# A change to a kernel

A Trainium2 kernel in raw Bass. Each change is traced through the code before it is run; then its result is given, and at the end why.

## The inputs

From the reference program:

~~~python
kernel_name = 'mk_perceiver_d4_seqx_r4_dc8f76'
~~~

The reference program's inputs, by name, type and shape:

~~~text
x: float32 [32, 64, 256]
ctx_1024: float32 [32, 256, 256]
mask_Bx1x1xS2_fk0: float32 [32, 1, 1, 256]
L0_xattn_Wq: float32 [256, 256]
L0_xattn_bq: float32 [256]
L0_xattn_Wk: float32 [256, 256]
L0_xattn_bk: float32 [256]
L0_xattn_Wv: float32 [256, 256]
L0_xattn_bv: float32 [256]
L0_xattn_Wo: float32 [256, 256]
L0_xattn_bo: float32 [256]
L0_attn_gamma: float32 [256]
L0_attn_beta: float32 [256]
L0_attn_Wqkv: float32 [256, 768]
L0_attn_Wout: float32 [256, 256]
L0_ffn_gW1: float32 [256, 256]
L0_ffn_gb1: float32 [256]
L0_ffn_gW2: float32 [8, 256]
L0_ffn_gb2: float32 [8]
L0_ffn_eW1: float32 [8, 1024, 256]
L0_ffn_eb1: float32 [8, 1024]
L0_ffn_eW2: float32 [8, 256, 1024]
L0_ffn_eb2: float32 [8, 256]
L1_xattn_ln_l_w: float32 [256]
L1_xattn_ln_l_b: float32 [256]
L1_xattn_ln_c_w: float32 [256]
L1_xattn_ln_c_b: float32 [256]
L1_xattn_Wq: float32 [256, 1024]
L1_xattn_Wkv: float32 [256, 2048]
L1_xattn_Wo: float32 [1024, 256]
L1_xattn_bo: float32 [256]
L1_attn_wq: float32 [256, 256]
L1_attn_wk: float32 [256, 256]
L1_attn_wv: float32 [256, 256]
L1_attn_wo: float32 [256, 256]
L1_attn_gn_w: float32 [256]
L1_attn_gn_b: float32 [256]
L1_ffn_Wg: float32 [256, 8]
L1_ffn_W_in: float32 [8, 256, 1024]
L1_ffn_W_out: float32 [8, 512, 256]
L2_attn_Wqkv: float32 [768, 256]
L2_attn_bqkv: float32 [768]
L2_attn_Wo: float32 [256, 256]
L2_attn_bo: float32 [256]
L2_attn_wq: float32 [16]
L2_attn_wk: float32 [16]
L2_ffn_tile_sigs: float32 [8, 32]
L2_ffn_W: float32 [8, 256, 256]
L2_ffn_b: float32 [8, 256]
L3_xattn_Wq: float32 [256, 256]
L3_xattn_bq: float32 [256]
L3_xattn_Wk: float32 [256, 256]
L3_xattn_bk: float32 [256]
L3_xattn_Wv: float32 [256, 256]
L3_xattn_bv: float32 [256]
L3_xattn_Wo: float32 [256, 256]
L3_xattn_bo: float32 [256]
L3_attn_W_zf: float32 [256, 128]
L3_attn_b_zf: float32 [128]
L3_attn_W_hf: float32 [256, 128]
L3_attn_b_hf: float32 [128]
L3_attn_W_zs: float32 [256, 128]
L3_attn_b_zs: float32 [128]
L3_attn_W_hs: float32 [256, 128]
L3_attn_b_hs: float32 [128]
L3_attn_W_g: float32 [256, 256]
L3_attn_b_g: float32 [256]
L3_ffn_w_gate: int32 [768, 256]
L3_ffn_w_up: int32 [768, 256]
L3_ffn_w_down: int32 [256, 768]
~~~

## The kernel

This version passes the check below. Parts that the changes do not touch are left out, as marked.

~~~python
import math
from contextlib import ExitStack, contextmanager
import concourse.bass as bass
from concourse import mybir
ALU = mybir.AluOpType
ACT = mybir.ActivationFunctionType
F32 = mybir.dt.float32
I32 = mybir.dt.int32
R32 = mybir.dt.float32r
AX_X = mybir.AxisListType.X
P = 128
BATCH = 32
SEQ = 64
DIM = 256
KC = DIM // P
TOKENS = BATCH * SEQ
TILES = TOKENS // P
# ... lines 18 to 32 left out
        def sb(name, shape, dt=F32):
            return ctx.enter_context(nc.sbuf_tensor(unique(name), shape, dt))
        def ps(name, shape, dt=F32):
            return ctx.enter_context(nc.psum_tensor(unique(name), shape, dt))
        def sem(name):
            s = nc.alloc_semaphore(unique(name))
            sems.append(s)
            return s
# ... lines 41 to 47 left out
    def __init__(self, eng, sem, base=0):
        self.eng, self.sem, self.base, self.n = eng, sem, base, 0
# ... lines 50 to 54 left out
    nc.tensor.matmul(dst, lhs[0], rhs[1], start=start, stop=False)
    nc.tensor.matmul(dst, lhs[1], rhs[0], start=False, stop=False)
    return nc.tensor.matmul(dst, lhs[0], rhs[0], start=False, stop=stop)
def keep_busy(nc, dst, operand, n):
    for _ in range(n):
        nc.tensor.matmul(dst, operand, operand, start=True, stop=True)
# ... lines 61 to 70 left out
        def sb(name, shape, dt=F32):
            return ctx.enter_context(nc.sbuf_tensor(unique(name), shape, dt))
        sems = []
        def sem(name):
            s = nc.alloc_semaphore(unique(name))
            sems.append(s)
            return s
# ... lines 78 to 83 left out
        self.s_w, self.s_b = sem("pj_w_loaded"), sem("pj_bias_loaded")
# ... lines 85 to 88 left out
class CrossWeights:
    NCT = 4
    def __init__(self, sb, sem, d, ctxT, wkv=None, bk=None, bv=None, ctx=None, wo=None, bo=None):
# ... lines 92 to 136 left out
    def prepare(self, pool):
        for u in range(2):
            pool.memset(self.V[u][:, :, :, :, :], 0.0).then_inc(self.s_set, 1)
        if self.OWN:
# ... lines 141 to 151 left out
            pool.tensor_copy(self.BVS[:, :, :], self.BV[:, :].unsqueeze(2).broadcast_to([P, KC, P])).then_inc(self.s_const, 1)
# ... lines 153 to 156 left out
class ClippedWeights:
    GB = 4
# ... lines 159 to 191 left out
    def prepare(self, pool):
# ... lines 193 to 218 left out
    def scales(self, dve, g):
# ... lines 220 to 222 left out
        if g >= 2:
            dve.wait_ge(self.s_norm, (g - 1) * self.GB)
# ... lines 225 to 227 left out
    def normalise(self, pool, b):
        g, t = b // self.GB, (b % self.GB) * 2
# ... lines 230 to 254 left out
        sp.dma_start(self.W1[:, :, :], rows_to_sbuf(d["L0_ffn_gW1T"])).then_inc(self.s_w, 16)
        sp.dma_start(self.B1[:, :], d["L0_ffn_gb1_col"]).then_inc(self.s_w, 16)
        sp.dma_start(self.W2S[:, :, :], rows_to_sbuf(d["L0_ffn_gW2T"])).then_inc(self.s_w, 16)
        sp.dma_start(self.B2S[:, :], row(d["L0_ffn_gb2"])).then_inc(self.s_w, 16)
class PositionWeights:
    E, DFF = 8, 1024
    def __init__(self, sb, sem, d):
# ... lines 262 to 270 stand in the diff
                "e p o -> p e o")).then_inc(self.s_w1, 16)
    def load2(self, sp, ob):
        sp.dma_start(self.W2N[:, :, :], self.d["L0_ffn_eW2T"][:, ob * P:(ob + 1) * P, :].rearrange("e p d -> p e d")).then_inc(self.s_w2, 16)
# ... lines 274 to 282 stand in the diff
            last = pool.tensor_copy(self.W1R[:, c, :, :], self.W1N[:, c, :, :].rearrange("p e o -> p o e"))
        last.then_inc(self.s_r1, 1)
    def reorder2(self, pool, ob):
        pool.wait_ge(self.s_w2, 16 * (ob + 1))
        pool.tensor_copy(self.W2R[:, :, :], self.W2N[:, :, :].rearrange("p e d -> p d e")).then_inc(self.s_r2, 1)
    def prepare(self, pool):
        self.reorder1(pool, 0)
# ... lines 290 to 310 left out
class HeadWeights:
# ... lines 312 to 322 left out
    def prepare(self, pool, c):
# ... lines 324 to 338 left out
    E = 8
# ... lines 340 to 357 left out
class QuantisedWeights:
# ... lines 359 to 371 left out
    def prepare(self, pool):
        for n, (src, dst) in enumerate(((self.WI[0], self.W[0]), (self.WI[1], self.W[1]), (self.WDI, self.WD))):
            pool.wait_ge(self.s_w[n], 16)
            pool.tensor_scalar(dst[:, :, :], src[:, :, :], 1.0 / 127.0, None, ALU.mult).then_inc(self.s_f, 1)
class ExpertWeights:
    E, F = 8, 512
    CAP = -(-2 * TOKENS * 5 // (8 * 4))
    def __init__(self, nc, sb, sem, d):
        self.d = d
        E, F, QT = self.E, self.F, self.CAP // P
        self.WG, self.OR, self.BE = sb("rt_w", [P, KC, E]), sb("rt_order", [P, E]), sb("rt_before", [P, P])
        self.BASE, self.SPARE = sb("rt_queue_starts", [P, E]), sb("rt_spare_rows", [P, 2 * TILES])
        self.G = sb("re_gate", [P, 2 * TILES])
# ... lines 385 to 390 left out
        self.xrows = nc.dram_tensor("expert_inputs", (TOKENS, DIM), F32, kind="Internal").ap()
        self.results = nc.dram_tensor("choice_results", (2 * TILES * P + self.E * self.CAP, DIM), F32, kind="Internal").ap()
# ... lines 393 to 408 left out
    def gather(self, pool, e):
        QT = self.CAP // P
# ... lines 411 to 420 left out
class GroupNorm:
# ... lines 422 to 424 left out
    def __init__(self, sb, sem, X, XNT, ident, ST, twice=False, affine=None, residual=False):
        self.X, self.XNT, self.ident, self.ST = X, XNT, ident, ST
# ... lines 427 to 432 left out
        self.shift, self.gain, self.back = sb("gn_shift", [P, TILES]), sb("gn_gain", [P, TILES]), sb("gn_back", [P, TILES])
# ... lines 434 to 437 left out
        self.s_n, self.s_back, self.s_f, self.s_out = sem("rows_normed"), sem("norm_added_back"), sem("norm_flipped"), sem("norm_stored")
# ... lines 439 to 456 left out
    def refine(self, eng, g):
        t = slice(g * self.GROUP, (g + 1) * self.GROUP)
        half, root, step, mean = self.half[:, t, :], self.root[:, t, :], self.step[:, t, :], self.MV[:, t, 0]
        shift, gain, back = self.shift[:, t], self.gain[:, t], self.back[:, t]
# ... lines 461 to 489 left out
        dst = dst.rearrange("p (c k n) -> p c k n", c=KC, k=2)
# ... lines 491 to 506 left out
def layernorm_transposed(nc, X, XNT, ident, ST, twice=False, affine=None, residual=False, rows=None, by_position=False, fresh=False,
                         loads=(), prepare=None, logits=None):
    NU = TILES // 2
    with stage(nc) as (sb, ps, sem):
# ... lines 511 to 524 left out
        with nc.Block() as block:
# ... lines 526 to 591 left out
            def _(act):
# ... lines 593 to 604 left out
                for u in range(NU):
                    act.wait_ge(s_flip, u + 1)
                    cols = slice(2 * u * P, (2 * u + 2) * P)
                    got = flip[u % 4][:, :, :, :]
# ... lines 609 to 618 left out
def project_transposed(nc, XNT, dst, held, chunks, aside=None):
    TC = 512
    NT = TOKENS // TC
    with stage(nc) as (sb, ps, sem):
        W, B, s_w, s_b = held.W, held.B, held.s_w, held.s_b
# ... lines 624 to 629 left out
        jobs = [(t, m) for t in range(NT) for m in range(chunks)]
# ... lines 631 to 705 left out
def cross_attention(nc, X, ST, QT, ident, ones, held, norm, mask=None, loads=(), ahead=None):
    OWN = held.OWN
    NB = BATCH
    WAYS = 4 if OWN else 2
    GR, NR = KC, 4
    FILLS = []
# ... lines 712 to 718 left out
    PLACE = {f: n for n, f in enumerate(FILLS)}
    with stage(nc) as (sb, ps, sem):
# ... lines 721 to 731 left out
        AT = [sb("ca_attendedT", [P, GR, P]) for _ in range(2)]
# ... lines 733 to 761 left out
        s_rb, s_ri, s_rt, s_o, s_at = sem("inv_sums_spread"), sem("inv_sums_ready"), sem("inv_sumsT_ready"), sem("attended"), sem("attendedT_ready")
        NW = 16 * (6 if OWN else 2)
        with nc.Block() as block:
# ... lines 765 to 845 left out
            def _(pe):
                def claim(f):
                    pe.wait_ge(s_empty, PLACE[f])
# ... lines 849 to 1014 left out
            def _(dve):
# ... lines 1016 to 1036 left out
                def attended(b):
                    dve.wait_ge(s_o, b + 1)
                    at = AT[b // 2 % 2][:, :, (b % 2) * SEQ:(b % 2 + 1) * SEQ]
# ... lines 1040 to 1087 left out
def clipped_cross_attention(nc, X, ST, XNT, QT, ident, ones, held, clip):
    NB, M, D = BATCH, 8, 64
    INNER = HEADS * D
    GB = 4
# ... lines 1092 to 1094 left out
    FILLS = [("K", 0, k) for k in range(4)]
# ... lines 1096 to 1099 left out
    PLACE = {f: n for n, f in enumerate(FILLS)}
# ... lines 1101 to 1106 left out
    with stage(nc) as (sb, ps, sem):
# ... lines 1108 to 1133 left out
        s_o, s_rd, s_at = sem("attended"), sem("inv_sums_ready"), sem("attended_scaled")
# ... lines 1135 to 1139 left out
        with nc.Block() as block:
# ... lines 1141 to 1175 left out
            def _(pe):
                def claim(f):
                    if turn(f) > 1:
                        pe.wait_ge(s_empty[bank(f)], turn(f) - 1)
                    return psA[bank(f)]
# ... lines 1181 to 1210 left out
                def scores(b, k):
# ... lines 1212 to 1221 left out
                    for m in range(M):
                        for j in range(2):
                            for h in range(2):
                                half, at = slice(h * D, (h + 1) * D), k * P + j * 64
# ... lines 1226 to 1392 left out
def linear_attention(nc, X, ST, XNT, ident, held, norm):
# ... lines 1394 to 1396 left out
    with stage(nc) as (sb, ps, sem):
# ... lines 1398 to 1406 left out
        A = sb("la_attended", [P, DIM])
        AT = sb("la_attendedT", [P, KC, P])
# ... lines 1409 to 1415 left out
        s_m, s_kv, s_o, s_d, s_a = sem("kv_summed"), sem("kv_ready"), sem("out_ready"), sem("dve_step"), sem("attended_ready")
        s_at, s_atc, s_y, s_x = sem("attended_flipped"), sem("attendedT_ready"), sem("out_projected"), sem("x_updated")
        with nc.Block() as block:
# ... lines 1419 to 1425 left out
            def _(pe):
# ... lines 1427 to 1446 left out
                def attend(i):
# ... lines 1448 to 1453 left out
                    last.then_inc(s_o, 1)
# ... lines 1455 to 1492 left out
            def _(act):
                def take(i):
                    if not is_first(i):
                        act.wait_ge(s_p, i)
                    nc.scalar.copy(XS[:, :, :], XNT[:, :, bass.ds(i * P, P)]).then_inc(s_xs, 1)
# ... lines 1498 to 1500 left out
                def result(i):
                    act.wait_ge(s_at, i + 1)
                    nc.scalar.copy(AT[:, :, :].rearrange("p a b -> p (a b)"), psT[:, 0:DIM]).then_inc(s_atc, 1)
# ... lines 1504 to 1522 left out
            def _(dve):
# ... lines 1524 to 1543 left out
                def divide(i):
                    link = Chain(dve, s_d, i * 2)
                    dve.wait_ge(s_o, i + 1)
# ... lines 1547 to 1549 left out
                    for g in range(2):
                        last = nc.vector.tensor_tensor(A[:, g * P:(g + 1) * P].rearrange("p (h d) -> p h d", h=8),
                                                       O[:, g, 0:P].rearrange("p (h d) -> p h d", h=8),
                                                       rden[:, g, :].unsqueeze(2).broadcast_to([P, 8, 16]), ALU.mult)
                    last.then_inc(s_a, 1)
                def update(i):
                    dve.wait_ge(s_y, i + 1)
                    x = X[:, bass.ds(i, 1), :]
                    nc.vector.tensor_tensor(x, psY[:, 0:DIM].unsqueeze(1), x, ALU.add).then_inc(s_x, 1)
# ... lines 1559 to 1571 left out
                dve.wait_ge(norm.s_back, TILES // 2)
                with dve.Fori(1, LAST) as i:
                    body(i)
                mask_sums(LAST)
                divide(LAST)
                update(LAST - 1)
                update(LAST)
def mixed_experts(nc, X, XNT, ident, ones, held, held_by_position):
    E, DFF, TC = 8, 1024, 512
    NT = TOKENS // TC
    with ExitStack() as outer:
# ... lines 1583 to 1594 stand in the diff
            psH = [ps("mg_psh", [P, 512]) for _ in range(2)]
            psG = ps("mg_psg", [P, 512])
            s_h, s_r, s_p = sem("hidden_projected"), sem("hidden_ready"), sem("batch_sums_ready")
            s_m, s_g, s_o = sem("mean_ready"), sem("gates_projected"), sem("gates_spread")
            jobs = [(m, t) for m in range(KC) for t in range(NT)]
            with nc.Block() as block:
                @block.gpsimd
                def _(pool):
                    held_by_position.prepare(pool)
                @block.tensor
                def _(pe):
                    pe.wait_ge(s_w, 64)
                    for n, (m, t) in enumerate(jobs):
# ... lines 1608 to 1614 left out
                    pe.wait_ge(s_o, 3)
# ... lines 1616 to 1621 left out
                def _(act):
                    act.wait_ge(s_w, 64)
                    for n, (m, t) in enumerate(jobs):
# ... lines 1625 to 1627 left out
                        nc.scalar.activation(hid[n % 2][:, :], psH[n % 2][:, :], ACT.Relu, bias=B1[:, m:m + 1]).then_inc(s_r, 1)
                @block.vector
                def _(dve):
                    SPC = TC // BATCH
                    nc.vector.tensor_reduce(FM[:, :], ident[:, :].rearrange("p (r o e) -> p o r e", r=4, o=4),
                                            mybir.AxisListType.XY, ALU.add).then_inc(s_o, 1)
                    dve.wait_ge(s_w, 64)
                    nc.vector.tensor_copy(W2[:, :, :].rearrange("p c (j e) -> p c j e", e=E),
                                          W2S[:, :, :].unsqueeze(2).broadcast_to([P, KC, P // E, E])).then_inc(s_o, 1)
                    nc.vector.tensor_copy(B2[:, :].rearrange("p (j e) -> p j e", e=E),
                                          B2S[:, :].unsqueeze(1).broadcast_to([1, P // E, E])).then_inc(s_o, 1)
                    for n, (m, t) in enumerate(jobs):
                        dve.wait_ge(s_r, n + 1)
                        nc.vector.tensor_reduce(HM[:, m, t * SPC:(t + 1) * SPC], hid[n % 2][:, :].rearrange("p (s b) -> p s b", b=BATCH),
                                                AX_X, ALU.add).then_inc(s_p, 1)
                    dve.wait_ge(s_p, len(jobs))
                    nc.vector.tensor_scalar(HA[:, :, :], HM[:, :, :], 1.0 / BATCH, None, ALU.mult).then_inc(s_m, 1)
                    dve.wait_ge(s_o, 3)
                    dve.wait_ge(s_g, 1)
                    G = psG[:, 0:SEQ]
# ... lines 1648 to 1655 stand in the diff
    OB = DFF // P
    NU = 4 * OB
# ... lines 1658 to 1679 stand in the diff
    with stage(nc) as (sb, ps, sem):
        EB1, EB2, W1R, W2R = held.EB1, held.EB2, held.W1R, held.W2R
        W1L, W2L = sb("mx_w1", [P, 8, DIM]), sb("mx_w2", [P, 16, P])
        MIXED = [sb("mx_mixed", [P, SEQ * P]) for _ in range(2)]
        HS_ = sb("mx_hidden", [P, 16, P])
        HT = sb("mx_hiddenT", [P, 16, P])
        Y = sb("mx_y", [P, 16, DIM])
        YX = MIXED[0][:, 0:TILES * DIM].rearrange("p (t n) -> p t n", n=DIM)
        PAIR = [ps("mx_mix_ps", [P, 2, 512]) for _ in range(3)]
        SM = [ps("mx_small_ps", [P, 512]) for _ in range(2)]
        s_b, s_r1, s_r2 = held.s_b, held.s_r1, held.s_r2
        s_mix, s_mix_act, s_mix_dve = sem("mixed"), sem("mixed_pair_emptied_by_act"), sem("mixed_pair_emptied_by_dve")
        s_small, s_small_act, s_small_dve = sem("small_job_done"), sem("small_emptied_by_act"), sem("small_emptied_by_dve")
        s_back, s_here, s_x = [sem(f"y_piece{n}_stored") for n in range(3)], [sem(f"y_by_token{h}_loaded") for h in range(2)], sem("x_updated")
        def mixed1(u):
# ... lines 1695 to 1711 stand in the diff
                def store(h, rows, piece):
# ... lines 1713 to 1722 stand in the diff
                    sp.wait_ge(s_r2, ob)
# ... lines 1724 to 1737 stand in the diff
                    ob, half, m = u // 4, u % 2, 4 * u + n
# ... lines 1739 to 1745 stand in the diff
                    for q in range(2):
                        for r in range(4):
                            rows = slice(32 * r, 32 * r + 32)
                            if u % 4 < 2:
                                w = W1L[rows, 4 * half + 2 * (n % 2) + q, (n // 2) * P:(n // 2 + 1) * P]
                            else:
                                w = W2L[rows, 8 * half + 2 * n + q, :]
                            last = nc.tensor.matmul(PAIR[(2 * m + r // 2) % 3][:, r % 2, q * 256:(q + 1) * 256], w,
                                                    GB[rows, :, :, :].rearrange("p k s o -> p (k s o)"), start=True, stop=True)
                    last.then_inc(s_mix, 1)
                def claim(j):
                    e = PLACE[j]
                    if e >= 2:
                        if SMALL[e - 2][0] in BY_ACT:
                            pe.wait_ge(s_small_act, emptied(BY_ACT, e - 2))
# ... lines 1761 to 1786 stand in the diff
                def apply2(u, n):
                    dst = claim(("Y", u, n))
                    if n == 0:
# ... lines 1790 to 1799 stand in the diff
                            last = nc.tensor.matmul(dst[32 * q:32 * q + 32, i * DH:(i + 1) * DH], HT[:, 4 * n + i, 32 * q:32 * q + 32],
                                                    mixed2(u)[:, s, :], start=not first, stop=(i == 3 or not first))
                    last.then_inc(s_small, 1)
                def turn1(ob, n):
                    dst = claim(("T1", ob, n))
                    pe.wait_ge(s_r1, ob + 1)
                    for i in range(4):
                        o = (2 * n + i // KC) * 16
                        last = nc.tensor.transpose(dst[:, i * P:(i + 1) * P], W1R[:, i % KC, o:o + 16, :].rearrange("p o e -> p (o e)"), ident[:, :])
                    last.then_inc(s_small, 1)
                def turn2(ob, n):
                    dst = claim(("T2", ob, n))
                    pe.wait_ge(s_r2, ob + 1)
# ... lines 1813 to 1815 left out
                    last.then_inc(s_small, 1)
                run = {"M": mix, "A": apply1, "F": flip, "Y": apply2, "T1": turn1, "T2": turn2}
                for n in range(NQ):
                    turn1(0, n)
                for n in range(NQ):
                    mix(0, n)
                pe.wait_ge(s_b, 128)
                for u in range(NU):
                    for kind, v, n in order(u):
                        run[kind](v, n)
            def part(u, n, r):
                if u % 4 < 2:
                    c, a = n // 2, n % 2
                    return mixed1(u)[:, c, :, :].rearrange("p s (a q r o) -> p a r q s o", a=2, q=2, r=4)[:, a, r]
                return mixed2(u)[:, :, :].rearrange("p s (n q r o) -> p n r q s o", n=4, q=2, r=4)[:, n, r]
            def bank(u, n, r):
                return PAIR[(2 * (4 * u + n) + r // 2) % 3][:, r % 2, :].rearrange("p (q s o) -> p q s o", q=2, o=4)
            @block.scalar
            def _(act):
                def mixed(u, n):
                    act.wait_ge(s_mix, 4 * u + n + 1)
                    for r in (0, 2):
                        nc.scalar.copy(part(u, n, r), bank(u, n, r)).then_inc(s_mix_act, 1)
# ... lines 1839 to 1846 stand in the diff
                    nc.scalar.copy(HT[:, 4 * n:4 * n + 4, :].rearrange("p a b -> p (a b)"), SM[e % 2][:, :]).then_inc(s_small_act, 1)
                def turned1(ob, n):
# ... lines 1849 to 1855 stand in the diff
                    mixed(0, n)
                for u in range(NU):
# ... lines 1858 to 1863 stand in the diff
                    dve.wait_ge(s_mix, 4 * u + n + 1)
                    for r in (1, 3):
                        nc.vector.tensor_copy(part(u, n, r), bank(u, n, r)).then_inc(s_mix_dve, 1)
                def result(u, n):
                    e = PLACE[("Y", u, n)]
                    dve.wait_ge(s_small, e + 1)
                    y = Y[:, 4 * n:4 * n + 4, u % 2 * DH:(u % 2 + 1) * DH]
                    got = SM[e % 2][:, :].rearrange("p (g n) -> p g n", n=DH)
                    if u // 4 == 0:
# ... lines 1873 to 1883 stand in the diff
                    for kind, v, n in order(u):
                        if kind in run:
                            run[kind](v, n)
                dve.wait_ge(s_here[0], 32)
                nc.vector.tensor_tensor(X[:, :, 0:DH], X[:, :, 0:DH], YX[:, :, 0:DH], ALU.add).then_inc(s_x, 1)
                dve.wait_ge(s_here[1], 64)
                nc.vector.tensor_tensor(X[:, 0:10, DH:DIM], X[:, 0:10, DH:DIM], YX[:, 0:10, DH:DIM], ALU.add).then_inc(s_x, 1)
                dve.wait_ge(s_x, 3)
            @block.gpsimd
            def _(pool):
                for ob in range(1, OB):
                    pool.wait_ge(s_small, PLACE[("T1", ob - 1, 3)] + 1)
                    held.reorder1(pool, ob)
                    pool.wait_ge(s_small, PLACE[("T2", ob - 1, 3)] + 1)
                    held.reorder2(pool, ob)
                pool.wait_ge(s_here[1], 64)
                nc.gpsimd.tensor_tensor(X[:, 10:TILES, DH:DIM], X[:, 10:TILES, DH:DIM], YX[:, 10:TILES, DH:DIM], ALU.add).then_inc(s_x, 1)
def first_maximum(nc, link, onehot, top, scratch, values, order, shape):
    link(nc.vector.tensor_reduce(top, values, AX_X, ALU.max))
    link(nc.vector.tensor_tensor(onehot, values, top.unsqueeze(2).broadcast_to(shape), ALU.is_equal))
    link(nc.vector.tensor_tensor(onehot, onehot, order.unsqueeze(1).broadcast_to(shape), ALU.mult))
    link(nc.vector.tensor_reduce(scratch, onehot, AX_X, ALU.max))
    link(nc.vector.tensor_tensor(onehot, onehot, scratch.unsqueeze(2).broadcast_to(shape), ALU.is_equal))
def route_tokens(nc, XN, ones, held):
    E, CAP = held.E, held.CAP
    CHOICES = 2 * TILES
    QT = CAP // P
    SLOTS = E * QT
    G, SLOT, TOKN, xrows, results = held.G, held.SLOT, held.TOKN, held.xrows, held.results
    WI, WO, WIS, WOS = held.WI, held.WO, held.WIS, held.WOS
    s_ih, s_il, s_oh, s_ol = held.s_ih, held.s_il, held.s_oh, held.s_ol
    with stage(nc) as (sb, ps, sem):
# ... lines 1916 to 1918 left out
        C = [P, CHOICES, E]
        L, PRB, P2 = sb("rt_logits", S), sb("rt_probs", S), sb("rt_probs_left", S)
        OH = sb("rt_onehot", [P, 2, TILES, E])
# ... lines 1922 to 1924 left out
        TOT, PLACE, KM, KB = sb("rt_totals", C), sb("rt_place", C), sb("rt_kept", C), sb("rt_kept_start", C)
# ... lines 1926 to 1931 left out
        A = sb("rt_in_lane", [P, CHOICES, P], R32)
        B = sb("rt_choice_by_slot_tile", [P, CHOICES, 2, SLOTS], R32)
# ... lines 1934 to 1939 left out
        s_eq, s_b, s_a, s_in, s_tok = sem("slot_tiles_matched"), sem("second_values_ready"), sem("lanes_matched"), sem("slots_summed"), sem("slots_ready")
        ZR = 8 * P
        GROUP = 8
        with nc.Block() as block:
# ... lines 1944 to 1963 left out
            def _(pe):
# ... lines 1965 to 1971 left out
                pe.wait_ge(s_b, 2)
# ... lines 1973 to 1978 left out
            def _(act):
                act.wait_ge(s_io, 1)
                nc.scalar.copy(IOTA[:, :], psN[:, 0:P]).then_inc(s_ct, 1)
                act.wait_ge(s_mx, 1)
                nc.scalar.activation(PRB[:, :, :], L[:, :, :], ACT.Exp).then_inc(s_e, 1)
                for c in range(KC):
                    act.wait_ge(held.s_wi, 16)
                    nc.scalar.copy(WIS[0][0][:, c, :], WI[:, c, :]).then_inc(s_ih, 1)
                act.wait_ge(held.s_wo, 16)
                nc.scalar.copy(WOS[0][0][:, :, :], WO[:, :, :]).then_inc(s_oh, 1)
                act.wait_ge(s_eq, 1)
                nc.scalar.activation(B[:, :, 0, :], EQ[:, :, :], ACT.Copy, scale=LANE[:, 0:1]).then_inc(s_b, 1)
            @block.vector
            def _(dve):
# ... lines 1993 to 1996 left out
                nc.vector.tensor_tensor(L[:, :, :], PL, m[:, :].unsqueeze(2).broadcast_to(S), ALU.subtract).then_inc(s_mx, 1)
# ... lines 1998 to 2068 left out
def routed_experts(nc, X, ST, XNT, XN, ident, held):
    E, F, CAP = held.E, held.F, held.CAP
    NF = F // P
    CHOICES = 2 * TILES
    QT = CAP // P
    HALF = CAP // 2
    NU = 2 * NF
    G, SLOT, XR, results = held.G, held.SLOT, held.XR, held.results
    WI, WO, WIS, WOS = held.WI, held.WO, held.WIS, held.WOS
    s_r, s_ih, s_il, s_oh, s_ol = held.s_r, held.s_ih, held.s_il, held.s_oh, held.s_ol
    with stage(nc) as (sb, ps, sem):
# ... lines 2080 to 2111 left out
        with nc.Block() as block:
# ... lines 2113 to 2217 left out
            def _(dve):
# ... lines 2219 to 2230 left out
                def hidden(e):
# ... lines 2232 to 2248 left out
                def result(e, j):
# ... lines 2250 to 2275 left out
def values_by_token(nc, XNT, VA, held):
    with stage(nc) as (sb, ps, sem):
        W, s_w = held.W, held.s_w
        out = [ps("vt_ps", [P, 512]) for _ in range(4)]
        s_mm, s_st, s_zero = sem("multiplied"), sem("stored"), sem("zeros_set")
# ... lines 2281 to 2302 left out
def normed_heads(nc, X, XNT, QKT, VA, ident, held, softmax, norm):
    NX, LAG = 3, 3
    with stage(nc) as (sb, ps, sem):
# ... lines 2306 to 2316 left out
        s_one, s_eps, s_xh, s_xl, s_p, s_b, s_v, s_sq = (sem("zeros_set"), sem("eps_set"), sem("x_high_ready"), sem("x_low_ready"), sem("projected"),
                                                         sem("qk_ready"), sem("values_ready"), sem("squares_ready"))
        s_r, s_rt, s_ri, s_n, s_f, s_out = (sem("squares_summed"), sem("root_taken"), sem("inverse_root_ready"), sem("normed"),
                                            sem("flipped"), sem("stored"))
# ... lines 2321 to 2440 left out
def softmax_attention(nc, X, ST, QKT, VA, ident, held):
    NR = 4
    with stage(nc) as (sb, ps, sem):
# ... lines 2444 to 2453 left out
        AT = [sb("sm_attendedT", [P, KC, P]) for _ in range(2)]
# ... lines 2455 to 2461 left out
        s_t, s_ta, s_td, s_o, s_at, s_y, s_x = (sem("probs_flipped"), sem("first_probsT_ready"), sem("last_probsT_ready"),
                                                sem("attended"), sem("attendedT_ready"), sem("out_projected"), sem("x_updated"))
        with nc.Block() as block:
# ... lines 2465 to 2488 left out
            def _(pe):
                def scores(i):
# ... lines 2491 to 2493 left out
                    for g in range(KC):
                        for b in range(2):
                            at = i * P + b * SEQ
# ... lines 2497 to 2609 left out
def retention_attention(nc, X, ST, QKT, VA, held):
    NR = 4
    with stage(nc) as (sb, ps, sem):
# ... lines 2613 to 2618 left out
        C = [sb("rn_centered", [P, 2, KC, SEQ]) for _ in range(2)]
# ... lines 2620 to 2623 left out
        AT = [sb("rn_attendedT", [P, KC, P]) for _ in range(2)]
# ... lines 2625 to 2629 left out
        s_o, s_rs, s_gm, s_mc, s_c, s_sq, s_ss, s_gv = (sem("attended"), sem("row_sums_ready"), sem("means_spread"), sem("means_ready"),
                                                        sem("centered"), sem("squares_ready"), sem("square_sums_ready"),
                                                        sem("vars_spread"))
        s_va, s_rt, s_rc, s_sc, s_at, s_y, s_x = (sem("vars_ready"), sem("stds_ready"), sem("rstds_ready"), sem("scales_ready"),
                                                  sem("attendedT_ready"), sem("out_projected"), sem("x_updated"))
        with nc.Block() as block:
# ... lines 2636 to 2708 left out
            def _(act):
# ... lines 2710 to 2717 left out
                def result(i):
# ... lines 2719 to 2806 left out
def choose_tiles(nc, X, ident, ones, WHICH, BT, d):
    E = 8
    with stage(nc) as (sb, ps, sem):
        B = sb("ct_b", [E, DIM])
# ... lines 2811 to 2816 left out
        OH = sb("ct_onehot", [P, 1, E])
# ... lines 2818 to 2821 left out
        s_in, s_one, s_w, s_sn, s_sc, s_d, s_oh, s_t, s_oht, s_b = (
# ... lines 2823 to 2868 left out
def tiled_experts(nc, X, XNT, ident, WHICH, BT, held):
    E, GS, RING = 8, 4, 4
    NJ = SEQ // (2 * GS)
    with stage(nc) as (sb, ps, sem):
        W, s_w = held.W, held.s_w
        WS = sb("te_w_picked", [P, RING, GS, KC, DIM])
        Y = [sb("te_y", [P, 2, DIM]) for _ in range(2)]
# ... lines 2876 to 2894 left out
        with nc.Block() as block:
# ... lines 2896 to 2900 left out
            def _(pe):
                keep_busy(nc, psX[1][:, 0, 0:P], ident[:, :], 10)
                def multiply(j):
# ... lines 2904 to 2908 left out
                    for k in range(2):
                        for c in range(KC):
                            for q in range(GS):
                                g = 2 * j + k
                                at = (g * GS + q) * BATCH
# ... lines 2914 to 2973 left out
def gated_recurrence(nc, X, ST, XNT, ident, held, aside, norm):
    TC = 512
    NT = TOKENS // TC
    with stage(nc) as (sb, ps, sem):
# ... lines 2978 to 2986 left out
        s_p, s_z, s_k, s_v, s_zero = (sem("projected"), sem("z_ready"), sem("keep_ready"), sem("input_ready"),
                                           sem("batch_starts_cleared"))
        s_h, s_g, s_ga, s_o, s_t, s_x = (sem("h_ready"), sem("gate_projected"), sem("gate_ready"), sem("out_ready"),
# ... lines 2990 to 3114 left out
def swiglu_quantised(nc, X, XNT, held):
    HID, TC = 768, 512
    NF = HID // P
    NT = TOKENS // TC
    TPC = TC // P
    ORDER = [("up", 0), ("up", 1), ("down", 0), ("up", 2), ("down", 1), ("up", 3), ("down", 2), ("down", 3)]
    with stage(nc) as (sb, ps, sem):
# ... lines 3122 to 3135 left out
        with nc.Block() as block:
# ... lines 3137 to 3171 left out
            def _(act):
                def high_input(t):
                    if t >= 2:
                        act.wait_ge(s_up, (t - 1) * NF)
                    for c in range(KC):
                        nc.scalar.copy(XS[0][:, c, t % 2, :], XNT[:, c, t * TC:(t + 1) * TC]).then_inc(s_xh, 1)
                def high(k):
# ... lines 3179 to 3182 left out
                    nc.scalar.copy(HT[n % 2][0][:, f, :], HF[k % 2][:, :]).then_inc(s_hh, 1)
# ... lines 3184 to 3190 left out
                for f in range(NF):
                    cols = slice(f * P, (f + 1) * P)
                    for u in range(2):
                        nc.scalar.copy(WS[u][0][:, :, cols], W[u][:, :, cols]).then_inc(s_wh, 1)
                for what, n in ORDER:
                    if what == "down":
                        continue
                    for f in range(NF):
# ... lines 3199 to 3202 left out
                        if k == 0:
                            nc.scalar.copy(WDS[0][:, :, :], WD[:, :, :]).then_inc(s_dh, 1)
# ... lines 3205 to 3251 left out
def perceiver(nc, d, out):
    _stages.clear()
    _names.clear()
    _pending.clear()
    kept = []
    with ExitStack() as ctx:
        X = ctx.enter_context(nc.sbuf_tensor("x_resident", [P, TILES, DIM], F32))
        XNT = ctx.enter_context(nc.sbuf_tensor("x_normed_transposed", [P, KC, TOKENS], F32))
        ident = ctx.enter_context(nc.sbuf_tensor("identity", [P, P], F32))
        ones = ctx.enter_context(nc.sbuf_tensor("ones", [P, P], F32))
        ST = ctx.enter_context(nc.sbuf_tensor("x_statistics", [P, TILES, 6], F32))
# ... lines 3263 to 3268 left out
        with held(nc, kept) as (sb, sem):
            a = LinearWeights(sb, sem, d)
            norm = GroupNorm(sb, sem, X, XNT, ident, ST, twice=True, residual=True, affine=(d["L0_attn_gamma_col"], d["L0_attn_beta_col"]))
            with held(nc, kept) as (sb, sem):
                q = ProjectionWeights(sb, sem, d["L0_xattn_Wq"], d["L0_xattn_bq_col"], KC)
                w = CrossWeights(sb, sem, d, ctx4, wkv=d["L0_xattn_Wkv"], bk=d["L0_xattn_bk_col"], bv=d["L0_xattn_bv_col"],
                                 wo=d["L0_xattn_Wo"], bo=d["L0_xattn_bo"])
                layernorm_transposed(nc, X, XNT, ident, ST, fresh=True, loads=(q, w))
                with nc.sbuf_tensor("l0x_qT", [P, KC, TOKENS], F32) as QT:
                    project_transposed(nc, XNT, QT, q, KC, aside=w)
                    cross_attention(nc, X, ST, QT, ident, ones, w, norm, loads=(a,))
            linear_attention(nc, X, ST, XNT, ident, a, norm)
# ... lines 3281 to 3287 stand in the diff
                w = ClippedWeights(sb, sem, d["ctx"], d["L1_xattn_ln_c_w_col"], d["L1_xattn_ln_c_b_col"], d["L1_xattn_Wkv"],
                                   d["L1_xattn_Wo"], d["L1_xattn_bo"])
                with nc.sbuf_tensor("l1x_qT", [P, 8, TOKENS], F32) as QT:
                    with held(nc, kept) as (sb, sem):
                        q = ProjectionWeights(sb, sem, d["L1_xattn_Wq"], None, 8)
                        layernorm_transposed(nc, X, XNT, ident, ST, twice=True, fresh=True,
                                             affine=(d["L1_xattn_ln_l_w_col"], d["L1_xattn_ln_l_b_col"]), loads=(q, w))
                        project_transposed(nc, XNT, QT, q, 8, aside=w)
                    clipped_cross_attention(nc, X, ST, XNT, QT, ident, ones, w, 11.0)
        if "L1a" in STAGES:
            with held(nc, kept) as (sb, sem):
                q, v = ProjectionWeights(sb, sem, d["L1_attn_Wqk"], None, 4), ValueWeights(sb, sem, d["L1_attn_Wv"])
                w = RetentionWeights(sb, sem, d)
                layernorm_transposed(nc, X, XNT, ident, ST, loads=(q, v, w))
# ... lines 3302 to 3306 left out
        if "L1f" in STAGES:
            with nc.sbuf_tensor("x_normed", [P, TILES, DIM], F32) as XN, held(nc, kept) as (sb, sem):
                w = ExpertWeights(nc, sb, sem, d)
                with nc.psum_tensor("rt_psl", [P, 512], F32) as w.psL:
                    layernorm_transposed(nc, X, XNT, ident, ST, rows=XN, loads=(w,), logits=w.logits)
# ... lines 3312 to 3328 left out
        with held(nc, kept) as (sb, sem):
            f = QuantisedWeights(sb, sem, d)
            with held(nc, kept) as (sb, sem):
                a = RecurrenceWeights(sb, sem, d)
                norm = GroupNorm(sb, sem, X, XNT, ident, ST)
                with held(nc, kept) as (sb, sem):
# ... lines 3335 to 3338 left out
                    with nc.sbuf_tensor("l3x_qT", [P, KC, TOKENS], F32) as QT:
# ... lines 3340 to 3425 left out
~~~

## The check

Each version is built for the chip and then run in the instruction-level simulator with its race detector on. The run must end, and the outputs must be finite and agree with the reference within bounds. A version can fail by a data race, a semaphore race, a deadlock, NaN or inf, wrong values, a read of memory that it has not written, or a refusal by the build. The simulator fills memory that was never written with NaN and refuses most reads of bytes that still belong to an earlier tile. The race detector takes semaphore waits and drains, with what follows from them, as order. Queue order serves between TensorE's matmuls and transposes, except in the row-tile case below; on another engine it does not order a compute instruction's write after an earlier compute instruction's read, whatever the distance. It also counts as data races, when nothing orders them, two engines on one PSUM bank and 32-partition quadrant, reads included; two matmuls from different row tiles of one tiling mode into one bank and quadrant; and two Pool instructions in which different Q7 cores both read or both write the same 16 partitions, the cores being counted from each operand's start partition. A wait on an engine's compute instruction covers its earlier compute instructions. Most reads of SBUF or PSUM bytes last written under another tensor's name are refused, padding included.

## Change 1, to the kernel above

~~~diff
--- before.py
+++ after.py
@@ -262,9 +262,9 @@
         self.d = d
         self.W1N, self.W2N = sb("mx_w1_by_input", [P, KC, self.E, P]), sb("mx_w2_by_hidden", [P, self.E, DIM])
         self.W1R, self.W2R = sb("mx_w1_expert_last", [P, KC, P, self.E]), sb("mx_w2_expert_last", [P, DIM, self.E])
-        self.EB1, self.EB2 = sb("mx_b1", [P, self.DFF]), sb("mx_b2", [P, DIM])
+        self.EB1, self.EB2 = sb("mx_b1", [32, 16, 4, 64]), sb("mx_b2", [32, 2, 4, P])
         self.s_w1, self.s_w2, self.s_b = sem("w1_loaded"), sem("w2_loaded"), sem("biases_loaded")
-        self.s_r1, self.s_r2 = sem("w1_reordered"), sem("w2_reordered")
+        self.s_r1, self.s_r2, self.s_zero = sem("w1_reordered"), sem("w2_reordered"), sem("bias_blocks_cleared")
     def load1(self, sp, ob):
         for c in range(KC):
             sp.dma_start(self.W1N[:, c, :, :], self.d["L0_ffn_eW1T"][:, c * P:(c + 1) * P, ob * P:(ob + 1) * P].rearrange(
@@ -274,9 +274,14 @@
     def load(self, sp):
         self.load1(sp, 0)
         self.load2(sp, 0)
-        for r in range(4):
-            sp.dma_start(self.EB1[32 * r:32 * r + self.E, :], self.d["L0_ffn_eb1"]).then_inc(self.s_b, 16)
-            sp.dma_start(self.EB2[32 * r:32 * r + self.E, :], self.d["L0_ffn_eb2"]).then_inc(self.s_b, 16)
+        sp.wait_ge(self.s_zero, 2)
+        for i in range(4):
+            rows = slice(8 * i, 8 * i + 8)
+            sp.dma_start(self.EB1[rows, :, i, :], self.d["L0_ffn_eb1"].rearrange("e (u o) -> e u o", o=64)).then_inc(self.s_b, 16)
+            sp.dma_start(self.EB2[rows, :, i, :], self.d["L0_ffn_eb2"].rearrange("e (u d) -> e u d", d=P)).then_inc(self.s_b, 16)
+    def clear(self, pool):
+        pool.memset(self.EB1[:, :, :, :], 0.0).then_inc(self.s_zero, 1)
+        pool.memset(self.EB2[:, :, :, :], 0.0).then_inc(self.s_zero, 1)
     def reorder1(self, pool, ob):
         pool.wait_ge(self.s_w1, 16 * KC * (ob + 1))
         for c in range(KC):
@@ -1583,12 +1588,13 @@
         def keep(name, shape):
             return outer.enter_context(nc.sbuf_tensor(name, shape, F32))
         GB = keep("me_gate_blocks", [P, 2, SEQ // 2, 4])
-        GR = keep("me_gate_rows", [P, SEQ, BATCH])
+        GR = keep("me_gate_rows", [P, 4, 4, BATCH])
         with stage(nc) as (sb, ps, sem):
             W1, B1, W2S, B2S, s_w = held.W1, held.B1, held.W2S, held.B2S, held.s_w
             W2 = sb("mg_w2_repeated", [P, KC, P])
             B2 = sb("mg_b2_repeated", [1, P])
             FM = sb("mg_four_mask", [P, 4])
+            G4 = sb("mg_group_gates", [P, 4, 4])
             hid = [sb("mg_hidden", [P, TC]) for _ in range(2)]
             HM = sb("mg_hidden_sum", [P, KC, SEQ])
             HA = sb("mg_hidden_mean", [P, KC, SEQ])
@@ -1648,8 +1654,15 @@
                     for o in range(4):
                         nc.vector.tensor_scalar(GB[:, :, :, o], G.rearrange("p (h s) -> p h s", h=2), FM[:, o:o + 1], None,
                                                 ALU.mult).then_inc(s_o, 1)
-                    nc.vector.tensor_copy(GR[:, :, :], G.unsqueeze(2).broadcast_to([P, SEQ, BATCH])).then_inc(s_o, 1)
-                    dve.wait_ge(s_o, 8)
+                    dve.wait_ge(s_o, 7)
+                    own = GB[:, :, :, :].rearrange("p k (m i q) o -> p (k m) i q o", m=2, i=4)
+                    nc.vector.tensor_tensor(G4[:, :, :], own[:, :, 0, :, 0], own[:, :, 1, :, 1], ALU.add).then_inc(s_o, 1)
+                    for o in range(2, 4):
+                        dve.wait_ge(s_o, 6 + o)
+                        nc.vector.tensor_tensor(G4[:, :, :], G4[:, :, :], own[:, :, o, :, o], ALU.add).then_inc(s_o, 1)
+                    dve.wait_ge(s_o, 10)
+                    nc.vector.tensor_copy(GR[:, :, :, :], G4[:, :, :].unsqueeze(3).broadcast_to([P, 4, 4, BATCH])).then_inc(s_o, 1)
+                    dve.wait_ge(s_o, 11)
         position_experts(nc, X, XNT, ident, held_by_position, GB, GR)
 def position_experts(nc, X, XNT, ident, held, GB, GR):
     E, DFF = 8, 1024
@@ -1658,22 +1671,24 @@
     NQ = 4
     GS = 4
     OH, DH = P // 2, DIM // 2
-    def quarters(u):
-        jobs = []
-        if u % 4 == 2:
-            jobs.append(("F", u - 1, 3))
+    def order(u):
+        ob, out = u // 4, []
+        mixes = [("M", u + 1, n) for n in range(NQ)] if u + 1 < NU else []
+        t1 = [("T1", ob + 1, n) for n in range(NQ)] if ob + 1 < OB else []
+        if u % 4 == 0:
+            between = [[("A", u, 0)], [("T2", ob, 0), ("T2", ob, 1)], [("A", u, 1)], [("T2", ob, 2), ("T2", ob, 3)]]
+        elif u % 4 == 1:
+            between = [[("A", u, 0)], [("A", u, 1)], [("F", u, 0), ("F", u, 1)], [("F", u, 2), ("F", u, 3)]]
+        elif u % 4 == 2:
+            between = [[("Y", u, 0), ("Y", u, 1)], t1[0:2], [("Y", u, 2), ("Y", u, 3)], t1[2:3]]
+        else:
+            between = [[("Y", u, 0), ("Y", u, 1)], t1[3:4], [("Y", u, 2)], [("Y", u, 3)]]
         for n in range(NQ):
-            jobs.append(("A" if u % 4 < 2 else "Y", u, n))
-            if u % 4 == 0:
-                jobs.append(("T2", u // 4, n))
-            if u % 4 == 1 and n >= 1:
-                jobs.append(("F", u, n - 1))
-            if u % 4 == 2 and u // 4 + 1 < OB:
-                jobs.append(("T1", u // 4 + 1, n))
-        return jobs
-    SMALL = [("T1", 0, n) for n in range(NQ)] + [j for u in range(NU) for j in quarters(u)]
+            out += mixes[n:n + 1] + between[n]
+        return out
+    SMALL = [("T1", 0, n) for n in range(NQ)] + [j for u in range(NU) for j in order(u) if j[0] != "M"]
     PLACE = {j: n for n, j in enumerate(SMALL)}
-    BY_ACT, BY_DVE = ("A", "F", "T1"), ("Y", "T2")
+    BY_ACT, BY_DVE = ("A", "F", "T1", "T2"), ("Y",)
     def emptied(users, n):
         return sum(j[0] in users for j in SMALL[:n + 1])
     back = nc.dram_tensor("me_rows_by_position", (2, SEQ * BATCH, DH), F32, kind="Internal").ap()
@@ -1695,17 +1710,10 @@
             return MIXED[u % 2][:, :].rearrange("p (c s o) -> p c s o", c=KC, s=SEQ)
         def mixed2(u):
             return MIXED[u % 2][:, :].rearrange("p (s d) -> p s d", s=SEQ)
-        def order(u):
-            mixes = [("M", u + 1, n) for n in range(NQ)] if u + 1 < NU else []
-            smalls = quarters(u)
-            out = mixes[0:1]
-            n = 0
-            for j in smalls:
-                if j[0] in ("A", "Y") and n:
-                    out += mixes[n:n + 1]
-                out.append(j)
-                n += j[0] in ("A", "Y")
-            return out
+        def fetch(queue, h, rows):
+            got = back[h].rearrange("(s t b) n -> b s t n", b=2, t=TILES)
+            for b in range(2):
+                queue.dma_start(YX[b * SEQ + rows.start:b * SEQ + rows.stop, :, h * DH:(h + 1) * DH], got[b, rows]).then_inc(s_here[h], 16)
         with nc.Block() as block:
             @block.sync
             def _(sp):
@@ -1713,10 +1721,6 @@
                     to = back[h, rows.start * BATCH:rows.stop * BATCH].rearrange("(g p) n -> p g n", p=P)
                     g = slice(rows.start // GS, rows.stop // GS)
                     sp.dma_start(to, Y[:, g, h * DH:(h + 1) * DH]).then_inc(s_back[piece], 16)
-                def fetch(h, rows):
-                    got = back[h].rearrange("(s t b) n -> b s t n", b=2, t=TILES)
-                    for b in range(2):
-                        sp.dma_start(YX[b * SEQ + rows.start:b * SEQ + rows.stop, :, h * DH:(h + 1) * DH], got[b, rows]).then_inc(s_here[h], 16)
                 for ob in range(1, OB):
                     sp.wait_ge(s_r1, ob)
                     held.load1(sp, ob)
@@ -1724,14 +1728,12 @@
                     held.load2(sp, ob)
                 sp.wait_ge(s_small_dve, emptied(BY_DVE, PLACE[("Y", NU - 2, 3)]))
                 store(0, slice(0, SEQ), 0)
-                sp.wait_ge(s_back[0], 16)
-                fetch(0, slice(0, SEQ))
                 for h in range(2):
                     sp.wait_ge(s_small_dve, emptied(BY_DVE, PLACE[("Y", NU - 1, 2 * h + 1)]))
                     store(1, slice(32 * h, 32 * h + 32), h + 1)
                 for h in range(2):
                     sp.wait_ge(s_back[h + 1], 16)
-                    fetch(1, slice(32 * h, 32 * h + 32))
+                    fetch(sp, 1, slice(32 * h, 32 * h + 32))
             @block.tensor
             def _(pe):
                 def mix(u, n):
@@ -1739,7 +1741,7 @@
                     if n == 0 and u % 4 == 0:
                         pe.wait_ge(s_small_act, emptied(BY_ACT, PLACE[("T1", ob, 3)]))
                     if n == 0 and u % 4 == 2:
-                        pe.wait_ge(s_small_dve, emptied(BY_DVE, PLACE[("T2", ob, 3)]))
+                        pe.wait_ge(s_small_act, emptied(BY_ACT, PLACE[("T2", ob, 3)]))
                     if m >= 1:
                         pe.wait_ge(s_mix_act, 2 * m - 1)
                         pe.wait_ge(s_mix_dve, 2 * m - 1)
@@ -1761,26 +1763,24 @@
                         else:
                             pe.wait_ge(s_small_dve, emptied(BY_DVE, e - 2))
                     return SM[e % 2]
-                def gates(g, r):
-                    return GR[32 * r:32 * r + E, g * GS:(g + 1) * GS, :].rearrange("p s b -> p (s b)")
-                def apply1(u, n):
-                    dst = claim(("A", u, n))
-                    if n == 0:
+                def apply1(u, h):
+                    dst = claim(("A", u, h))
+                    if h == 0:
                         pe.wait_ge(s_mix_act, 2 * (4 * u + 4))
                         pe.wait_ge(s_mix_dve, 2 * (4 * u + 4))
-                    at = u // 4 * P + u % 2 * OH
-                    for i in range(4):
-                        nc.tensor.matmul(dst[:, i * OH:(i + 1) * OH], gates(4 * n + i, n), EB1[32 * n:32 * n + E, at:at + OH], start=(i == 0), stop=False)
-                    for i in range(4):
+                    for n in range(2):
+                        nc.tensor.matmul(dst[:, n * 256:(n + 1) * 256], GR[0:32, 2 * h + n, :, :].rearrange("p q b -> p (q b)"),
+                                         EB1[:, u // 4 * 2 + u % 2, :, :].rearrange("p i o -> p (i o)"), start=(n == 0), stop=False)
+                    for i in range(8):
                         for c in range(KC):
                             for q in range(GS):
-                                s = (4 * n + i) * GS + q
+                                s = (8 * h + i) * GS + q
                                 last = nc.tensor.matmul(dst[32 * q:32 * q + 32, i * OH:(i + 1) * OH], XNT[:, c, s * BATCH:(s + 1) * BATCH],
-                                                        mixed1(u)[:, c, s, :], start=False, stop=(i == 3 and c == KC - 1))
+                                                        mixed1(u)[:, c, s, :], start=False, stop=(i == 7 and c == KC - 1))
                     last.then_inc(s_small, 1)
                 def flip(u, n):
                     dst = claim(("F", u, n))
-                    pe.wait_ge(s_small_act, emptied(BY_ACT, PLACE[("A", u, n)]))
+                    pe.wait_ge(s_small_act, emptied(BY_ACT, PLACE[("A", u, n // 2)]))
                     for i in range(4):
                         last = nc.tensor.transpose(dst[:, i * P:(i + 1) * P], HS_[:, 4 * n + i, :], ident[:, :])
                     last.then_inc(s_small, 1)
@@ -1790,10 +1790,10 @@
                         pe.wait_ge(s_mix_act, 2 * (4 * u + 4))
                         pe.wait_ge(s_mix_dve, 2 * (4 * u + 4))
                     pe.wait_ge(s_small_act, emptied(BY_ACT, PLACE[("F", u // 4 * 4 + 1, n)]))
-                    first, at = u // 4 == 0, u % 2 * DH
+                    first = u // 4 == 0
                     if first:
-                        for i in range(4):
-                            nc.tensor.matmul(dst[:, i * DH:(i + 1) * DH], gates(4 * n + i, n), EB2[32 * n:32 * n + E, at:at + DH], start=(i == 0), stop=False)
+                        nc.tensor.matmul(dst[:, :], GR[0:32, n, :, :].rearrange("p q b -> p (q b)"),
+                                         EB2[:, u % 2, :, :].rearrange("p i d -> p (i d)"), start=True, stop=False)
                     for i in range(4):
                         for q in range(GS):
                             s = (4 * n + i) * GS + q
@@ -1839,8 +1839,8 @@
                 def hidden(u, n):
                     e = PLACE[("A", u, n)]
                     act.wait_ge(s_small, e + 1)
-                    to = HS_[:, 4 * n:4 * n + 4, u % 2 * OH:(u % 2 + 1) * OH]
-                    nc.scalar.activation(to, SM[e % 2][:, 0:4 * OH].rearrange("p (g o) -> p g o", o=OH), ACT.Relu).then_inc(s_small_act, 1)
+                    to = HS_[:, 8 * n:8 * n + 8, u % 2 * OH:(u % 2 + 1) * OH]
+                    nc.scalar.activation(to, SM[e % 2][:, :].rearrange("p (g o) -> p g o", o=OH), ACT.Relu).then_inc(s_small_act, 1)
                 def flipped(u, n):
                     e = PLACE[("F", u, n)]
                     act.wait_ge(s_small, e + 1)
@@ -1849,7 +1849,11 @@
                     e = PLACE[("T1", ob, n)]
                     act.wait_ge(s_small, e + 1)
                     nc.scalar.copy(W1L[:, 2 * n:2 * n + 2, :].rearrange("p a c -> p (a c)"), SM[e % 2][:, :]).then_inc(s_small_act, 1)
-                run = {"M": mixed, "A": hidden, "F": flipped, "T1": turned1}
+                def turned2(ob, n):
+                    e = PLACE[("T2", ob, n)]
+                    act.wait_ge(s_small, e + 1)
+                    nc.scalar.copy(W2L[:, 4 * n:4 * n + 4, :].rearrange("p j f -> p (j f)"), SM[e % 2][:, :]).then_inc(s_small_act, 1)
+                run = {"M": mixed, "A": hidden, "F": flipped, "T1": turned1, "T2": turned2}
                 for n in range(NQ):
                     turned1(0, n)
                 for n in range(NQ):
@@ -1858,6 +1862,8 @@
                     for kind, v, n in order(u):
                         if kind in run:
                             run[kind](v, n)
+                act.wait_ge(s_back[0], 16)
+                fetch(act, 0, slice(0, SEQ))
             @block.vector
             def _(dve):
                 def mixed(u, n):
@@ -1873,11 +1879,7 @@
                         nc.vector.tensor_copy(y, got).then_inc(s_small_dve, 1)
                     else:
                         nc.vector.tensor_tensor(y, got, y, ALU.add).then_inc(s_small_dve, 1)
-                def turned2(ob, n):
-                    e = PLACE[("T2", ob, n)]
-                    dve.wait_ge(s_small, e + 1)
-                    nc.vector.tensor_copy(W2L[:, 4 * n:4 * n + 4, :].rearrange("p j f -> p (j f)"), SM[e % 2][:, :]).then_inc(s_small_dve, 1)
-                run = {"M": mixed, "Y": result, "T2": turned2}
+                run = {"M": mixed, "Y": result}
                 for n in range(NQ):
                     mixed(0, n)
                 for u in range(NU):
@@ -3281,7 +3283,7 @@
         if "L0f" in STAGES:
             with held(nc, kept) as (sb, sem):
                 g, w = GateWeights(sb, sem, d), PositionWeights(sb, sem, d)
-                layernorm_transposed(nc, X, XNT, ident, ST, by_position=True, loads=(g, w))
+                layernorm_transposed(nc, X, XNT, ident, ST, by_position=True, loads=(g, w), prepare=w.clear)
                 mixed_experts(nc, X, XNT, ident, ones, g, w)
         if "L1x" in STAGES:
             with held(nc, kept) as (sb, sem):
~~~

### Trace

1. The hunks in diff order:
- PositionWeights: `EB1` goes from [P,1024] to [32,16,4,64] and `EB2` from [P,256] to [32,2,4,128]. Semaphore `s_zero` is new.
- `load`: a wait on `s_zero`, then 8 DMAs into 8-row blocks. New `clear` has two Pool memsets.
- mixed_experts: `GR` becomes [P,4,4,32] and `G4` is new. `s_o` now runs to 11.
- position_experts: `quarters` is replaced by `order(u)`. `SMALL`, `PLACE` and `BY_ACT` change (T2 goes to ACT).
- `fetch` moves out of sync and takes a queue. SP no longer fetches h=0.
- `mix`: the T2 wait moves to `s_small_act`.
- `apply1` has two halves, and its bias matmuls have K=32, N=256. `flip` waits on `n // 2`. `apply2` has one bias matmul with N=512.
- ACT: `hidden` is widened, `turned2` is added, and the h=0 fetch comes at the end. DVE loses `turned2`.
- The call to `layernorm_transposed` gains `prepare=w.clear`.

2. Sizes. `EB1` grows from 4096 to 16384 bytes per partition and `EB2` from 1024 to 4096. `GR` shrinks from 8192 to 2048, and `G4` adds 64 bytes. The total cannot be formed, because many allocations are left out.

3. Who writes `EB1` before PE reads it? `clear` increments `s_zero` twice, and `sp.wait_ge(self.s_zero, 2)` precedes the DMAs. The 8 DMAs give 8 x 16 = 128 on `s_b`, and PE has `pe.wait_ge(s_b, 128)` before the first `order(0)` job. DMA shapes: `EB1[rows, :, i, :]` is [8,16,64] and the source view is [8,16,64]. `EB2` has [8,2,128] on both sides. The place where `layernorm_transposed` calls `prepare` is left out, so whether Pool reaches it independently of SP cannot be read here.

4. Does `G4` hold the right gates? `FM[p,o]` is 1 where (p % 32) // 8 == o. `own[:, m, i, q, o]` is G at position 16m + 4i + q, masked by o. Summing i = o over 0..3 gives `G4[8o+e, m, q]` = gate at 16m + 4o + q. The `s_o` values are: 3 before, 7 after the four GB writes, 8 after the first add. The o=2 trip waits 8 and gives 9, the o=3 trip waits 9 and gives 10, then the wait for 10, the copy to 11 and the wait for 11. Each same-engine read-after-write has a wait, so this closes.

5. Bias matmuls. In `apply1(u, h)` the stationary operand is `GR[0:32, 2h+n]` with M=128, and the moving operand is [32,256]. Row 8i+e contributes only to block i. Position 16(2h+n)+4i+q equals ((8h + 4n + i) * 4 + q), which is the `s` of the K=128 matmuls. The EB1 index 2*ob + u%2 equals the old offset divided by 64. Flags: n=0 starts and clears the bank bits in all four quadrants; n=1 with `start=False` finds clear bits and overwrites columns 256..511; the rest add. That matches the zero-region rule of the Trainium skill's PSUM page. In `apply2` the single N=512 matmul fills one 2 KiB bank, with the same block argument. `mix` uses other row tiles, but into `PAIR` banks, not `SM`. This closes.

6. The job numbering, by hand:
- T1(0,0..3): places 0..3.
- order(0): M(1,0), A0 (4), M(1,1), T2 0,1 (5,6), M(1,2), A1 (7), M(1,3), T2 2,3 (8,9).
- order(1): M(2,0), A0 (10), M(2,1), A1 (11), M(2,2), F0,F1 (12,13), M(2,3), F2,F3 (14,15).
- order(2): M(3,0), Y0,Y1 (16,17), M(3,1), T1(1,0),T1(1,1) (18,19), M(3,2), Y2,Y3 (20,21), M(3,3), T1(1,2) (22).
- order(3): M(4,0), Y0,Y1 (23,24), M(4,1), T1(1,3) (25), M(4,2), Y2 (26), M(4,3), Y3 (27).

7. Is every `mix` wait met by jobs ahead of it on PE?
- M(0,0) waits on T1(0,3), place 3, which PE issued before. Value 4 is reachable.
- M(2,0), at the head of order(1), waits on T2(0,3), place 9, which is in order(0). `emptied(BY_ACT, 9)` = 4 + 6 = 10, and ACT runs T2 through `turned2`. Reachable.
- M(4,0), at the head of order(3), has u=4 and ob=1. The unchanged lines are `if n == 0 and u % 4 == 0:` and `pe.wait_ge(s_small_act, emptied(BY_ACT, PLACE[("T1", ob, 3)]))`. That is T1(1,3) at place 25, three PE jobs further on in the same queue (after Y0, Y1 and M(4,1)).

8. The value needed at M(4,0): ACT jobs in places 0..25 are 4 (T1) + 6 (order 0) + 6 (order 1) + 3 (T1 in order 2) + 1 (T1(1,3)) = 20. Could ACT reach 20 some other way? Each of its small jobs increments `s_small_act` once, and copies of `mixed` increment `s_mix_act` instead. Jobs up to T1(1,2) give 19. The twentieth is `turned1(1, 3)`, which waits for `s_small >= 26`. `s_small` stands at 23 while PE is blocked, because places 23, 24 and 25 come after M(4,0). PE therefore waits for ACT and ACT waits for PE, on every schedule.

9. Did the old order avoid this? `quarters(2)` appended ("T1", 1, n) for all four n inside u % 4 == 2, so T1(1,3) preceded M(4,0). The new order passes only `t1[0:2]` and `t1[2:3]` in u=2 and leaves `t1[3:4]` for u=3, while the mixer's wait stayed. The cycle is real.

10. Remaining places.
- `flip(1, n)` waits for A(1, n//2), places 10 and 11, before F at 12..15: fine.
- `W1L` rewritten by `turned1(1, ..)` follows the last M(1,3) read on PE through `s_small`: fine. `W2L` is alike.
- ACT's final fetch into `YX` (MIXED[0]) follows `s_back[0]`, which follows the u=30 results. u=31 uses MIXED[1]. Each `s_here[h]` is fed by only one queue.

11. Weighing. No earlier certain fault shows in the printed lines; space and the place of `prepare` are unseen. The cycle of step 8 is met at the first change of output block and does not depend on timing. The forecast is a deadlock: PE holds at `s_small_act >= 20` with the count at 19.

Verdict before the run: it deadlocks (chance of passing: 2 in 100).

### Result

The version deadlocked.

~~~text
DeadlockException: Deadlock detected!
simulate(): machine quiescent with 29 timeline(s) still parked — deadlock:
  core 0 I-11639: parked on SemWait { wait: SyncWait { sync_type: semaphore, id: 150, ant_name: Some("s8_mixed_1"), wait_mode: sem_ge_imm, wait_value: Some(17), wait_reg: None }, receive_overhead_ns: 8 }
  core 0 I-12254: parked on SemWait { wait: SyncWait { sync_type: semaphore, id: 150, ant_name: Some("s8_mixed_1"), wait_mode: sem_ge_imm, wait_value: Some(17), wait_reg: None }, receive_overhead_ns: 7 }
[cut]
~~~

## Trying a fix

Steps 7 and 8 found this. The two printed waits for `s8_mixed_1` at 17 fit `4 * u + n + 1` at u=4, n=0: the emptiers of M(4,0), which PE never issues. The message is cut before any wait at 20. Each half of `W1L` needs its own wait.

~~~diff
--- before.py
+++ after.py
@@ -1739,6 +1739,6 @@
                 def mix(u, n):
                     ob, half, m = u // 4, u % 2, 4 * u + n
-                    if n == 0 and u % 4 == 0:
-                        pe.wait_ge(s_small_act, emptied(BY_ACT, PLACE[("T1", ob, 3)]))
+                    if n == 0 and u % 4 < 2:
+                        pe.wait_ge(s_small_act, emptied(BY_ACT, PLACE[("T1", ob, 2 * half + 1)]))
                     if n == 0 and u % 4 == 2:
                         pe.wait_ge(s_small_act, emptied(BY_ACT, PLACE[("T2", ob, 3)]))
~~~

The mixes of u=4 read `W1L` entries 0 to 3, and M(4,0) now waits for T1(1,1), place 19, count 18. The mixes of u=5 read entries 4 to 7, and M(5,0) waits for T1(1,3), place 25, count 20; both places precede their mixes, in every later block too. `turned1(1, 3)` may overlap M(4,2), but on other bytes. No space is added. The main risk is a hidden fault in the bias blocks, the moved fetch or left-out `prepare` code. Chance of passing: 89 in 100.

The patched version passed the check.

The run confirms that the smaller thresholds break the cycle and that no second fault shows in the check; the patched version was not run on a chip. The patch cures the fault and keeps the new job order. "Each half of `W1L` needs its own wait" is too strong: `order` is another place to mend, by issuing `T1(ob + 1, 3)` in `u % 4 == 2`, with the old wait kept.

## Why change 1 failed

The rule comes from the code: a queue cannot pass a wait whose increment depends on later work in the same queue. Before the change, `quarters` issued all four T1 jobs of the next block in `u % 4 == 2`, ahead of its first mix. The Trainium skill's page on debugging hangs lists an unsatisfiable set of semaphore waits as a usual cause, so a chip would hang too (not run).

The trace in hindsight. The trace's forecast was right, and step 8 decided it.

Step 7's "three PE jobs further on" is loosely worded, though its bracket names the jobs between correctly. After `M(4,0)` come `Y(3,0)`, `Y(3,1)`, `M(4,1)`, then `T1(1,3)`, which is the fourth job; three stand between. The conclusion does not depend on it. Step 8 also leaves out that ACT parks earlier, at `mixed(4, 0)`, before reaching `turned1(1, 3)`.

Steps 2 and 3 left space and the call of `prepare` open. The run of the failing version got past building, and the patched version keeps both and passes, which settles them for the check.

To carry over. When a job list is rebuilt while the waits that look up its places stay, check for each wait that nothing its count needs comes later in the same engine's order, at the first group boundary as well as at the start.
